# A change to a kernel

A Trainium2 kernel in raw Bass. Each change is traced through the code before it is run; then its result is given, and at the end why.

## The inputs

From the reference program:

~~~python
kernel_name = 'mk_gnn_resnorm_d1_gnn_r8_827ac8'
_drawn_inputs = setup_inputs
def setup_inputs(seed: int=0):
    np.random.seed(seed)
    _w = jnp.asarray
    def _rec_inputs():
        import jax
        import jax.numpy as jnp
        _gk = jax.random.key(seed)
        x = -0.000202 + 1 * jax.random.normal(jax.random.fold_in(_gk, 1), (12500, 64), jnp.float32)
        src = jax.random.randint(jax.random.fold_in(_gk, 2), (200000,), 0, 12500, jnp.int32)
        dst = jnp.minimum((12500 * jax.random.uniform(jax.random.fold_in(_gk, 3), (200000,)) ** 2.0).astype(jnp.int32), 99999)
        _o = jnp.argsort(dst, stable=True)
        src = src[_o]
        dst = dst[_o]
        edge_attr_41 = -0.000138925 + 0.999911 * jax.random.normal(jax.random.fold_in(_gk, 12), (200000, 41), jnp.float32)
        return (x, src, dst, edge_attr_41)
    x, src, dst, edge_attr_41 = _rec_inputs()
    def _L0_gnn_setup():
        import jax, jax.numpy as jnp
        import numpy as np
        N_NODES = 12500
        N_EDGES = 150000
        NODE_F = 64
        EDGE_F = 41
        EPS = 1e-05
        def _bn(x, gamma, beta):
            m = x.mean(axis=0)
            v = x.var(axis=0)
            return gamma * (x - m) * jax.lax.rsqrt(v + EPS) + beta
        key = jax.random.key(seed)
        ks = jax.random.split(key, 12)
        cat = 2 * NODE_F + EDGE_F
        return {'node_feats': jax.random.normal(ks[0], (N_NODES, NODE_F), dtype=jnp.float32), 'edge_feats': jax.random.normal(ks[1], (N_EDGES, EDGE_F), dtype=jnp.float32), 'src': jax.random.randint(ks[2], (N_EDGES,), 0, N_NODES, dtype=jnp.int32), 'dst': jax.random.randint(ks[3], (N_EDGES,), 0, N_NODES, dtype=jnp.int32), 'W1': jax.random.normal(ks[4], (NODE_F, cat), dtype=jnp.float32) / np.sqrt(cat), 'b1': jnp.zeros((NODE_F,), dtype=jnp.float32), 'W2': jax.random.normal(ks[5], (NODE_F, cat), dtype=jnp.float32) / np.sqrt(cat), 'b2': jnp.zeros((NODE_F,), dtype=jnp.float32), 'g1': jnp.ones((NODE_F,), dtype=jnp.float32), 'bt1': jnp.zeros((NODE_F,), dtype=jnp.float32), 'g2': jnp.ones((NODE_F,), dtype=jnp.float32), 'bt2': jnp.zeros((NODE_F,), dtype=jnp.float32), 'g3': jnp.ones((NODE_F,), dtype=jnp.float32), 'bt3': jnp.zeros((NODE_F,), dtype=jnp.float32)}
    _L0_gnn_all = _L0_gnn_setup()
    _L0_gnn_in = {k: v for k, v in _L0_gnn_all.items() if k in ('W1', 'b1', 'W2', 'b2', 'g1', 'bt1', 'g2', 'bt2', 'g3', 'bt3')}
    del _L0_gnn_all
    return {'x': x, 'src': src, 'dst': dst, 'edge_attr_41': edge_attr_41, 'L0_gnn_W1': _L0_gnn_in['W1'], 'L0_gnn_b1': _L0_gnn_in['b1'], 'L0_gnn_W2': _L0_gnn_in['W2'], 'L0_gnn_b2': _L0_gnn_in['b2'], 'L0_gnn_g1': _L0_gnn_in['g1'], 'L0_gnn_bt1': _L0_gnn_in['bt1'], 'L0_gnn_g2': _L0_gnn_in['g2'], 'L0_gnn_bt2': _L0_gnn_in['bt2'], 'L0_gnn_g3': _L0_gnn_in['g3'], 'L0_gnn_bt3': _L0_gnn_in['bt3']}
def setup_inputs(seed=0):
    import zlib
    import numpy as np
    out = dict(_drawn_inputs(seed))
    spreads = {'L0_gnn_b1': (0.0, 2.0),
     'L0_gnn_b2': (0.0, 0.1),
     'L0_gnn_g1': (1.0, 0.6),
     'L0_gnn_bt1': (0.0, 0.8),
     'L0_gnn_g2': (1.0, 0.6),
     'L0_gnn_bt2': (0.0, 2.0),
     'L0_gnn_g3': (1.0, 0.2),
     'L0_gnn_bt3': (0.0, 0.1)}
    factors = {}
    for name, (base, spread) in spreads.items():
        noise = np.random.default_rng([zlib.crc32(name.encode()), seed]).standard_normal(out[name].shape)
        drawn = base * np.exp(spread * noise) if base else spread * noise
        out[name] = jnp.asarray(drawn.astype(out[name].dtype))
    for name, factor in factors.items():
        out[name] = (out[name] * factor).astype(out[name].dtype)
    return out
~~~

## The kernel

This version passes the check below. Parts that the changes do not touch are left out, as marked.

~~~python
import numpy as np
import concourse.bass as bass
from concourse import mybir
from contextlib import ExitStack
F32 = mybir.dt.float32
I32 = mybir.dt.int32
ALU = mybir.AluOpType
ACT = mybir.ActivationFunctionType
AX = mybir.AxisListType
N_NODES, N_EDGES, F, EDGE_F = 12500, 200000, 64, 41
EPS = 1e-5
P = 128
HALF = 512
TILES = HALF // P
GROUPS = N_EDGES // (2 * HALF)
CHUNK = 3
CHUNKS = GROUPS // CHUNK
T_HALF = (N_EDGES - GROUPS * 2 * HALF) // 2
T_P = 80
# ... lines 20 to 22 left out
MAIN = GROUPS * 2 * HALF
NODE_TILES = -(-N_NODES // P)
N_PAD = NODE_TILES * P
WIN = 84
WINDOWS = -(-N_NODES // WIN)
PAIRS = 7
BLOCKS = NODE_TILES // (2 * PAIRS)
PARTS_OF_BLOCK = [slice(0, 4), slice(4, PAIRS)]
E_ROWS = P - WIN
# ... lines 32 to 35 left out
class Halves:
    def __init__(self, half, tile):
        self.half, self.tile, self.tiles = half, tile, half // tile
FULL, RAGGED = Halves(HALF, P), Halves(T_HALF, T_P)
def after(eng, sem, count):
    if isinstance(count, int) and count <= 0:
        return
    eng.wait_ge(sem, count)
# ... lines 44 to 52 left out
class Item:
    def __init__(self, c, slot, turn):
        self.c, self.slot, self.turn = c, slot, turn
        ragged = isinstance(c, int) and c == CHUNKS
        self.size, self.groups = (RAGGED, 1) if ragged else (FULL, CHUNK)
    def cols(self, buf):
        return buf[:] if self.size is FULL else buf[:, 0, 0:self.size.half]
def pipeline(eng, slots, lag, body):
    def step(t, s, turn):
        def back(k):
            c = t - k
            if isinstance(c, int) and not 0 <= c <= CHUNKS:
                return None
            return Item(c, (s - k) % slots, turn + (s - k) // slots)
# ... lines 67 to 75 left out
def build(nc, xt, x_nodes, src_t, src_r, dst_t, dst_r, dst_h, dst_hr, e_main,
          x, w_dst, w_src, w_edges, b1, norms, out):
    ctx = ExitStack()
    with ctx:
        def dram(name, shape, dt=F32):
            return nc.dram_tensor(name, shape, dt, kind="Internal").ap()
        q_table = dram("q_table", [N_PAD, F])
        p_table = dram("p_table", [N_PAD, F])
# ... lines 84 to 88 left out
        near_mem = dram("near_mem", [GROUPS, P, TILES * WIN])
        edge_mem_r = dram("edge_mem_r", [P, T_HALF])
        def keep(name, shape, dt=F32):
            return ctx.enter_context(nc.sbuf_tensor(name, shape, dt))
        def sem(name):
            return ctx.enter_context(nc.semaphore(name))
# ... lines 95 to 107 left out
        iota_row = keep("iota_row", [P, WIN])
# ... lines 109 to 113 left out
        bumps = sem("bumps")
# ... lines 115 to 122 left out
        with stage:
            def sb(name, shape, dt=F32):
                return stage.enter_context(nc.sbuf_tensor(name, shape, dt))
# ... lines 126 to 130 left out
            rows = [sb(f"rows{s}", [P, TILES, 2, F]) for s in range(S)]
            spare = s_all[:, 7:].rearrange("p s k w -> p (s k w)")[:, BLOCKS * PAIRS * P:]
            xg = [spare[:, s * HALF:(s + 1) * HALF] for s in range(2)]
            into_pair = [sb(f"into_z{s}", [P, 2, 2, HALF]) for s in range(2)]
            into_z = [into_pair[s // 2][:, s % 2] for s in range(S)]
            with_w = [sb(f"with_w{s}", [P, 2, F]) for s in range(S)]
            hot = [into_pair[s // 2][0:WIN, s % 2] for s in range(S)]
            e_in = [into_pair[s][WIN:] for s in range(2)]
            q_in = [with_w[s][0:Q_ROWS] for s in range(S)]
            d_in = sb("d_in", [WIN, 2, 2, HALF])
            near_pair = [sb(f"near_one{s}", [P, 2, TILES, WIN]) for s in range(2)]
            base_all = sb("base_all", [P, HALVES])
            z_pair = [sb(f"z_sb{s}", [P, 2, HALF]) for s in range(2)]
            z_sb = [z_pair[s // 2][:, s % 2] for s in range(S)]
            with_w_all = sb("with_w_all", [P, F])
            qw_in = with_w_all[0:WIN]
            w_rows = sb("w_rows", [P, P])
            w_q = sb("w_q", [P, P])
            b1_all = sb("b1_all", [P, F])
# ... lines 150 to 160 left out
            dst_ri = sb("dst_ri", [2, 1, T_HALF], I32)
            dst_rrf = sb("dst_rrf", [2, 1, T_HALF])
            low = sb("low", [D_ROWS, 3, D_HALVES])
            low_r = sb("low_r", [2, 3, 1])
            low_i = sb("low_i", [D_ROWS, D_HALVES], I32)
            low_ri = sb("low_ri", [2, 1], I32)
            reach_row = sb("reach_row", [1, HALVES])
            farthest = sb("farthest", [1, 1])
            iota_p = sb("iota_p", [P, 1])
            win_col = sb("win_col", [P, WINDOWS])
            z_ps = [stage.enter_context(nc.psum_tensor(f"z_ps{s}", [P, HALF], F32)) for s in range(2)]
            xg_ps = [stage.enter_context(nc.psum_tensor(f"xg_ps{s}", [P, HALF], F32)) for s in range(2)]
            node_ps = stage.enter_context(nc.psum_tensor("node_ps", [P, HALF], F32))
# ... lines 174 to 180 stand in the diff
                sem(n) for n in ("tiles_in", "tiles_cast", "places_made", "iota_set", "near_made"))
            near_stored = [sem(f"near_stored{s}") for s in range(2)]
            src_in, dst_in, w_in, w_in2 = sem("src_in"), sem("dst_in"), sem("w_in"), sem("w_in2")
            x_loaded = [sem(f"x_loaded{n}") for n in range(BLOCKS)]
            q_stored = sem("q_stored")
            projected, q_biased = sem("projected"), sem("q_biased")
            p_projected, p_copied, p_stored = sem("p_projected"), sem("p_copied"), sem("p_stored")
            dst_cast, lows, bases_out, bases_in, flag_set = (sem(n) for n in ("dst_cast", "lows", "bases_out", "bases_in", "flag_set"))
            made, masks, prep = sem("made"), sem("masks"), sem("prep")
            loaded = [sem(f"loaded{s}") for s in range(2)]
            d_loaded = sem("d_loaded")
            q_low, q_high = ([sem(f"{n}{s}") for s in range(S)] for n in ("q_low", "q_high"))
            gathered = [sem(f"gathered{s}") for s in range(S)]
            z_stored = [sem(f"z_stored{s}") for s in range(2)]
# ... lines 195 to 200 stand in the diff
            R_SLOT, R_TURN = GROUPS % S, GROUPS // S
            FETCH_AT = (GROUPS // S * S - 32) // 2
            COUNTED = GROUPS // S * S - S
# ... lines 204 to 211 stand in the diff
                sp.dma_start(src_idx[:], src_t).then_inc(src_in, 16)
                sp.dma_start(dst_hi, dst_h).then_inc(dst_in, 16)
                sp.dma_start(dst_ri[:], dst_hr).then_inc(dst_in, 16)
                sp.dma_start(w_q[:], w_dst).then_inc(w_in, 16)
                sp.dma_start(b1_all[:], b1.partition_broadcast(P)).then_inc(w_in, 16)
                for n in range(BLOCKS):
                    sp.dma_start(x_in[n], xt[n]).then_inc(x_loaded[n], 16)
                sp.dma_start(dst_ti, dst_t).then_inc(tiles_in, 16)
                sp.dma_start(dst_tri, dst_r).then_inc(tiles_in, 16)
                sp.wait_ge(dst_cast, 2)
                sp.dma_start(dst_f[:, 0:MAIN].rearrange("a (p w) -> (a p) w", p=D_ROWS),
                             dst_hf.rearrange("p h w -> p (h w)")).then_inc(bases_out, 16)
                sp.dma_start(dst_f[:, MAIN:].rearrange("a (p w) -> (a p) w", p=2), dst_rrf[:, 0, :]).then_inc(bases_out, 16)
# ... lines 225 to 233 left out
                def fetch_ahead(n):
                    c = C_SLOTS + n
                    last = ((c + 1) * CHUNK - 1) // 2
                    for s in range(2):
                        sp.wait_ge(z_stored[s], 16 * ((last - s) // 2 + 1))
# ... lines 239 to 243 left out
                def spread_dst(j):
                    after(sp, hot_ready, j * 2)
                    if isinstance(j, int) and j == PAIRS_OF - 1:
                        sp.dma_start(d_in[:, 0], dst_f[:, j * 4 * HALF:MAIN].rearrange("a (h w) -> a h w", h=2).partition_broadcast(WIN)
                                     ).then_inc(d_loaded, 16)
                        sp.dma_start(d_in[:, 1, :, 0:T_HALF], dst_f[:, MAIN:].rearrange("a (h w) -> a h w", h=2).partition_broadcast(WIN)
                                     ).then_inc(d_loaded, 16)
                    else:
                        sp.dma_start(d_in[:].rearrange("p q h w -> p (q h w)"), dst_f[:, bass.ds(j * 4 * HALF, 4 * HALF)].partition_broadcast(WIN)
                                     ).then_inc(d_loaded, 16)
                def four_bases(i):
                    _, bases = nc.values_load_multi_w_load_instructions(
                        base_s[:, bass.ds(i * 2 * S, 2 * S)], engines=[mybir.EngineType.SP], min_val=0, max_val=N_PAD - WIN,
                        skip_runtime_bounds_check_because="the bases are clipped to this range where they are made")
                    return bases
                def load(j, s, bases, general):
                    if isinstance(j, int) and FETCH_AT <= j and 2 * (j - FETCH_AT) < EARLY + C_SLOTS:
                        fetch_ahead(2 * (j - FETCH_AT))
                        fetch_ahead(2 * (j - FETCH_AT) + 1)
                    if isinstance(j, int) and j == 0:
                        spread_dst(0)
                    if not isinstance(j, int) or j >= 2:
                        store_near(j - 2, s)
                        sp.wait_ge(z_ready, j * 2 - 2)
# ... lines 268 to 271 left out
                    if not isinstance(j, int) or j > 0:
                        spread_dst(j)
                    if general:
                        for q in range(2):
                            with sp.Fori(0, WINDOWS) as w:
                                sp.wait_ge(win_used, (j * 2 + q) * WINDOWS + w + 1)
                                sp.dma_start(qw_in[:], q_table[bass.ds(w * WIN, WIN), :]).then_inc(win_loaded, 16)
# ... lines 279 to 306 left out
            def _(gp):
                def gather(j, g, s, size, table):
                    if s % 2 == 0:
                        gp.wait_ge(idx_ready, j + 1 + (isinstance(j, int) and j == PAIRS_OF - 1))
                        after(gp, z_ready, j * 2 - 2)
                        gp.sem_inc(bumps, 1)
                    for t in range(size.tiles):
                        for h in range(2):
                            j = h * size.tiles + t
                            gp.indirect_dma_start(out=rows[s][0:size.tile, t, h, :], out_offset=None, in_=table,
                                                  in_offset=bass.IndirectOffsetOnAxis(ap=idx[s][0:size.tile, j:j + 1], axis=0)
# ... lines 318 to 320 left out
                gp.iota(iota_row[:], [[1, WIN]], base=0, channel_multiplier=0, allow_small_or_imprecise_dtypes=True).then_inc(made, 1)
                gp.iota(iota_p[:], [[0, 1]], base=0, channel_multiplier=1, allow_small_or_imprecise_dtypes=True).then_inc(made, 1)
                gp.iota(win_col[:], [[WIN, WINDOWS]], base=0, channel_multiplier=1, allow_small_or_imprecise_dtypes=True).then_inc(made, 1)
                for n, (t, off) in enumerate(((ident, 0), (fold, 0), (fold, -F), (fold, F))):
# ... lines 325 to 327 left out
                for g in range(S):
                    gather(g // 2, g, g, FULL, x)
                gp.wait_ge(p_stored, 16 * BLOCKS)
                with gp.Fori(1, R_TURN) as i:
                    for s in range(S):
                        gather(i * 2 + s // 2, i * S + s, s, FULL, p_table)
                for g in range(R_TURN * S, GROUPS):
                    gather(g // 2, g, g % S, FULL, p_table)
                gather(GROUPS // 2, GROUPS, R_SLOT, RAGGED, p_table)
            @blk.tensor
            def _(pe):
                pe.wait_ge(w_in, 32)
                for n in range(BLOCKS):
                    pe.wait_ge(x_loaded[n], 16)
                    for i, part in enumerate(PARTS_OF_BLOCK):
                        after(pe, q_biased, 2 * n + i - 1)
                        for b in range(part.start, part.stop):
                            mm = pe.matmul(q_ps[i][:, b - part.start, :], x_in[n][:, b, :], w_q[:], start=True, stop=True)
                        mm.then_inc(projected, 1)
                pe.wait_ge(w_in2, (4 + S) * 16)
                for n in range(BLOCKS):
                    for i, part in enumerate(PARTS_OF_BLOCK):
                        after(pe, p_copied, 2 * n + i - 1)
                        for b in range(part.start, part.stop):
                            mm = pe.matmul(p_ps[i][:, b - part.start, :], x_in[n][:, b, :], w_rows[:], start=True, stop=True)
                        mm.then_inc(p_projected, 1)
# ... lines 354 to 382 stand in the diff
                    eye = ident[0:size.tile, 0:size.tile]
                    if isinstance(g, int) and g < S:
                        after(pe, xg_ready, g - 1)
                        for t in range(size.tiles):
                            mm = pe.transpose(xg_ps[s % 2][:, t * size.tile:(t + 1) * size.tile], edges(t), eye)
                        mm.then_inc(turned, 1)
# ... lines 389 to 396 stand in the diff
                        group(g, g % S, g // S, FULL, general)
                    with pe.Fori(2, R_TURN) as i:
                        for s in range(S):
                            group(i * S + s, s, i, FULL, general)
                    for g in range(R_TURN * S, GROUPS):
                        group(g, g % S, R_TURN, FULL, general)
                    group(GROUPS, R_SLOT, R_TURN, RAGGED, general)
                    pair_sums(pe, fold, tmp, pair, aggr, paired)
                pe.wait_ge(flag_set, 1)
                spread = pe.value_load(flag[:], min_val=0, max_val=1)
                with pe.If(spread < 1):
                    all_groups(False)
                with pe.Else():
                    pe.sem_inc(win_used, 1)
                    all_groups(True)
            @blk.scalar
            def _(act):
# ... lines 414 to 416 left out
                for s in range(S):
                    act.dma_start(with_w[s][Q_ROWS:], w_edges).then_inc(w_in2, 16)
                act.dma_start(with_w_all[WIN:], w_edges[WIN - Q_ROWS:, 0, :]).then_inc(w_in2, 16)
                q_view, p_view = (table.rearrange("(p n b) f -> n p (b f)", p=P, b=2 * PAIRS) for table in (q_table, p_table))
                for n in range(BLOCKS):
                    act.wait_ge(q_biased, 2 * n + 2)
                    act.dma_start(q_view[n], q_out[n].rearrange("p b f -> p (b f)")).then_inc(q_stored, 16)
                for n in range(BLOCKS):
                    for i, part in enumerate(PARTS_OF_BLOCK):
                        act.wait_ge(p_projected, 2 * n + i + 1)
                        act.activation(p_out[n][:, part, :], p_ps[i][:, 0:part.stop - part.start, :], ACT.Copy).then_inc(p_copied, 1)
                    act.wait_ge(p_copied, 2 * n + 2)
                    act.dma_start(p_view[n], p_out[n].rearrange("p b f -> p (b f)")).then_inc(p_stored, 16)
                def copy_rows(g, s, size):
                    act.wait_ge(turned, g + 1)
# ... lines 432 to 442 stand in the diff
                def four_bases(i):
                    _, bases = nc.values_load_multi_w_load_instructions(
                        base_s[:, bass.ds(i * 2 * S, 2 * S)], engines=[mybir.EngineType.Activation], min_val=0, max_val=N_PAD - WIN,
                        skip_runtime_bounds_check_because="the bases are clipped to this range where they are made")
                    return bases
                def load_q(s, turn, bases):
                    after(act, q_high[s], 16 * turn)
                    act.dma_start(q_in[s][:, 1, :], q_table[bass.ds(bases[2 * s + 1], Q_ROWS), :]).then_inc(q_high[s], 16)
                def four(i):
                    bases = four_bases(i + 1)
                    for s in range(S):
                        g = i * S + s
                        if isinstance(i, int) and i == 0:
                            copy_rows(g, s, FULL)
                        copy_z(g, s, i, FULL)
                        if s % 2 == 1:
                            store_pair(i * 2 + s // 2, s // 2)
                            load_q(s - 1, i + 1, bases)
                            load_q(s, i + 1, bases)
                act.wait_ge(bases_in, 3 * 16)
                act.wait_ge(q_stored, 16 * BLOCKS)
                bases = four_bases(0)
                for s in range(S):
                    load_q(s, 0, bases)
                four(0)
                with act.Fori(1, R_TURN) as i:
                    four(i)
                for g in range(R_TURN * S, GROUPS):
                    copy_z(g, g % S, R_TURN, FULL)
                    if g % 2 == 1:
                        store_pair(g // 2, g // 2 % 2)
                act.wait_ge(z_copied, GROUPS)
                act.dma_start(edge_mem[GROUPS - 1], z_sb[(GROUPS - 1) % S]).then_inc(z_stored[R_SLOT // 2], 16)
                copy_z(GROUPS, R_SLOT, R_TURN, RAGGED)
                act.wait_ge(z_copied, GROUPS + 1)
                act.dma_start(edge_mem_r, z_sb[R_SLOT][:, 0:T_HALF]).then_inc(z_stored[R_SLOT // 2], 16)
                for s in range(S):
                    act.wait_ge(q_high[s], 16 * (R_TURN + 1))
                act.preload_act_table_set("sqrt_and_others")
                for s in range(2):
                    act.wait_ge(z_stored[s], 16 * ((PAIRS_OF - s + 1) // 2 + (s == R_SLOT // 2)))
                act.wait_ge(aggr, 3)
                act.activation(tmp[:, 7:8], tmp[:, 6:7], ACT.Sqrt).then_inc(rooted, 1)
                act.preload_act_table_set("sigmoid_and_others")
            @blk.vector
            def _(v):
                def indices(j, s):
                    if isinstance(j, int) and j == PAIRS_OF - 1:
                        v.tensor_copy(idx[2 * s], src_idx[:, GROUPS - 1, :]).then_inc(idx_ready, 1)
                        v.tensor_copy(idx[2 * s + 1][0:T_P, 0:2 * T_TILES], src_idx_r[:]).then_inc(idx_ready, 1)
# ... lines 493 to 505 left out
                for lo in (low, low_r):
                    v.tensor_scalar(lo[:, 0, :], lo[:, 0, :], float(N_PAD - WIN), None, ALU.min).then_inc(prep, 1)
# ... lines 508 to 512 left out
                v.sem_inc(lows, 1)
                for n in range(BLOCKS):
                    for i, part in enumerate(PARTS_OF_BLOCK):
                        pairs = part.stop - part.start
                        v.wait_ge(projected, 2 * n + i + 1)
                        v.tensor_tensor(q_out[n][:, part, :].rearrange("p b (h f) -> p (b h) f", f=F),
                                        q_ps[i][:, 0:pairs, :].rearrange("p b (h f) -> p (b h) f", f=F),
                                        b1_all[:].rearrange("p (a f) -> p a f", a=1).broadcast_to([P, 2 * pairs, F]), ALU.add).then_inc(q_biased, 1)
# ... lines 521 to 523 left out
                v.tensor_scalar(node_col[:], base_all[:], iota_p[:], None, ALU.add).then_inc(prep, 1)
# ... lines 525 to 541 left out
                def near_of(j, s, turn):
                    if isinstance(j, int) and j == PAIRS_OF - 1:
                        to, places, shape = near_pair[s][:, 0], rel[:, GROUPS - 1:GROUPS, 0:TILES], [P, TILES, WIN]
                        places = places.rearrange("p k (t a) -> p (k t) a", a=1)
                        row = iota_ps.rearrange("p (a n) -> p a n", a=1)
                    else:
                        to, places, shape = near_pair[s][:], rel[:, bass.ds(j * 2, 2), 0:TILES], [P, 2, TILES, WIN]
                        places = places.rearrange("p k (t a) -> p k t a", a=1)
                        row = iota_ps.rearrange("p (a b n) -> p a b n", a=1, b=1)
                    after(v, near_stored[s], 16 * turn)
                    v.tensor_tensor(to, row.broadcast_to(shape), places.broadcast_to(shape), ALU.is_equal).then_inc(near_made, 1)
                def make_hot(g, s, turn, size, general):
                    if s % 2 == 0:
                        v.wait_ge(d_loaded, 32 * turn + 16 * (s // 2) + (32 if isinstance(g, int) and g == GROUPS - 1 else 16))
                    if not general:
                        shape = [WIN, 2, size.half]
                        v.tensor_tensor(hot[s][:, :, 0:size.half], d_in[:, s % 2, :, 0:size.half],
                                        node_col[0:WIN, bass.ds(g * 2, 2)].rearrange("p (h a) -> p h a", a=1).broadcast_to(shape),
                                        ALU.is_equal).then_inc(hot_ready, 1)
                    else:
                        v.sem_inc(bumps, 1)
                        with v.Fori(0, WINDOWS) as k:
                            v.wait_ge(win_used, g * WINDOWS + k + 1)
                            for h in range(2):
                                hots = v.tensor_scalar(hot[s][:, h, 0:size.half], d_in[:, s % 2, h, 0:size.half],
                                                       win_col[0:WIN, bass.ds(k, 1)], None, ALU.is_equal)
                            hots.then_inc(win_hot, 1)
                        v.wait_ge(win_hot, g * WINDOWS + WINDOWS)
                        v.sem_inc(hot_ready, 1)
                def group(g, s, turn, size, general):
                    if isinstance(g, int) and g + 1 == GROUPS:
                        make_hot(GROUPS, R_SLOT, R_TURN, RAGGED, general)
                    elif size is FULL:
                        make_hot(g + 1, (s + 1) % S, turn + (s + 1) // S, FULL, general)
# ... lines 576 to 581 stand in the diff
                        near_of(turn * 2 + s // 2, s // 2, turn)
                    elif isinstance(g, int) and g == GROUPS - 1:
                        near_of(PAIRS_OF - 1, s // 2, turn)
                def all_groups(general):
                    make_hot(0, 0, 0, FULL, general)
                    for g in range(S):
                        group(g, g, 0, FULL, general)
                    with v.Fori(1, GROUPS // S - 1) as i:
                        for s in range(S):
                            group(i * S + s, s, i, FULL, general)
                    v.wait_ge(z_counted, COUNTED)
                    v.bn_aggr(tmp[:, 10:12], stats[:, 0:COUNTED, :]).then_inc(summed_up, 1)
                    v.wait_ge(summed_up, 1)
                    v.tensor_scalar(summary[:, 0:1], tmp[:, 10:11], 0.0, float(COUNTED * HALF), ALU.mult, ALU.add).then_inc(summed_up, 1)
                    v.tensor_copy(summary[:, 1:2], tmp[:, 10:11]).then_inc(summed_up, 1)
                    v.tensor_scalar(summary[:, 2:3], tmp[:, 11:12], float(COUNTED * HALF), None, ALU.mult).then_inc(summed_up, 1)
                    for g in range(COUNTED, GROUPS):
                        group(g, g % S, g // S, FULL, general)
                    group(GROUPS, R_SLOT, R_TURN, RAGGED, general)
                    v.wait_ge(summed_up, 4)
                    norm_coefficients(v, late_stats, z_counted, GROUPS + 1, gb[:, 0:1], gb[:, 1:2], bn1,
# ... lines 603 to 612 left out
        with stage:
            def sb(name, shape, dt=F32):
                return stage.enter_context(nc.sbuf_tensor(name, shape, dt))
# ... lines 616 to 619 left out
            z_loaded = [sem(f"z_loaded{s}") for s in range(S)]
            r_loaded, gated, s_counted, s_kept = sem("r_loaded"), sem("gated"), sem("s_counted"), sem("s_kept")
            aggr, paired, rooted, bn2_steps = sem("aggr2"), sem("paired2"), sem("rooted2"), sem("bn2_steps")
# ... lines 623 to 625 left out
            ones_set, high_steps, high_set, highs = (sem(n) for n in ("ones_set", "high_steps", "high_set", "highs"))
            MAIN_CHUNKS = CHUNKS - S - EARLY
            def in_order(eng, body):
                rounds(eng, MAIN_CHUNKS, S, lambda n, s, turn: body(n, n + S + EARLY, s, turn))
                for c in range(S):
                    body(MAIN_CHUNKS + c, c, c, -(-(MAIN_CHUNKS - c) // S))
            def last_in_slot(n, c):
                if isinstance(c, int) and c < S:
# ... lines 634 to 637 left out
            def _(sp):
                def load(n, c, s, turn):
                    if isinstance(n, int) and n < S:
                        return
                    after(sp, s_counted, EARLY + last_in_slot(n, c) + 1)
# ... lines 643 to 650 left out
            def _(act):
                for n in range(EARLY):
                    act.activation(early[n], early[n], ACT.Sigmoid, scale=bn1[:, 0:1], bias=bn1[:, 1:2]).then_inc(gated, 1)
                def gate(n, c, s, turn):
                    after(act, z_loaded[s], 16 * turn)
# ... lines 656 to 669 left out
            def _(v):
# ... lines 671 to 675 left out
                def count(n, c, s, turn):
# ... lines 677 to 685 left out
                v.tensor_tensor(high[:, 0:1], bn2[:, 0:1], bn2[:, 1:2], ALU.add).then_inc(high_steps, 1)
# ... lines 687 to 691 left out
                v.tensor_tensor(high_count[:], pair_ps[0:1, 2:3], beyond[:], ALU.add).then_inc(high_steps, 1)
# ... lines 693 to 705 left out
        with stage:
            def sb(name, shape, dt=F32):
                return stage.enter_context(nc.sbuf_tensor(name, shape, dt))
            H, BATCH, KEPT = 6, 6, C_SLOTS + EARLY
            h_buf = [sb(f"h_buf{s}", [P, CHUNK, HALF]) for s in range(H)]
            h_rows = [sb(f"h_rows{s}", [P, CHUNK, TILES, P]) for s in range(2)]
            near = [sb(f"near{s}", [P, CHUNK * 2 * TILES, WIN]) for s in range(2)]
# ... lines 713 to 715 left out
            near_loaded = [sem(f"near_loaded{s}") for s in range(2)]
            win_start = sb("win_start", [P, WINDOWS])
            win_rel = sb("win_rel", [P, 2 * TILES])
            turn_ps = [stage.enter_context(nc.psum_tensor(f"turn_ps{s}", [P, TILES, P], F32)) for s in range(4)]
            sum_ps = [stage.enter_context(nc.psum_tensor(f"sum_ps{s}", [P, 512], F32)) for s in range(CHUNK)]
            iota_ps = stage.enter_context(nc.psum_tensor("iota_ps", [P, 512], F32))
            iota_set = sem("iota_set3")
            z_loaded = [sem(f"z_loaded3{s}") for s in range(S)]
            gated = sem("gated3")
            cleared, raised, capped, logged, lined, maxed, h_ready = (
                sem(n) for n in ("cleared", "raised", "capped", "logged", "lined", "maxed", "h_ready"))
            h_turned, rows_ready, near_ready, summed, rel_made, win_near, win_summed, win_added = (
                sem(n) for n in ("h_turned", "rows_ready", "near_ready", "summed", "rel_made", "win_near", "win_summed", "win_added"))
            def turn_of(m, k):
                return turn_ps[(m.slot * CHUNK + k) % 4]
            def here(m):
                return isinstance(m.c, int) and m.c < S
            def ready(m):
                return isinstance(m.c, int) and m.c < KEPT
# ... lines 735 to 743 left out
            def _(sp):
                def step(back, general):
                    m = back(0)
                    if m and not here(m):
                        after(sp, h_ready, m.c - S + 1)
                        sp.dma_start(m.cols(s_in[m.slot]), chunk_of(m.c) if m.size is FULL else edge_mem_r).then_inc(z_loaded[m.slot], 16)
                    m = back(S)
                    if m and m.size is FULL and not general:
                        after(sp, summed, (m.c - 1) * CHUNK)
# ... lines 753 to 756 left out
            def _(act):
                def gate(m):
                    act.wait_ge(z_loaded[m.slot], 16 * m.turn)
                    act.activation(m.cols(s_in[m.slot]), m.cols(s_in[m.slot]), ACT.Sigmoid, scale=bn1[:, 0:1], bias=bn1[:, 1:2]).then_inc(gated, 1)
                def step(back, general):
# ... lines 762 to 770 left out
                    if m := back(0):
                        if not ready(m):
                            act.wait_ge(gated, m.c - KEPT + 1)
                        elif not here(m):
                            act.wait_ge(z_loaded[m.slot], 16 * m.turn)
                        after(act, h_turned, (m.c - H + 1) * CHUNK)
                        act.activation(m.cols(h_buf[m.slot % H]), m.cols(s_in[m.slot]), ACT.Exp, scale=bn2[:, 0:1], bias=bn2[:, 1:2]).then_inc(raised, 1)
                        if general:
                            after(act, maxed, m.c)
# ... lines 780 to 783 left out
            def _(gp):
                gp.iota(win_start[:], [[WIN, WINDOWS]], base=0, channel_multiplier=0, allow_small_or_imprecise_dtypes=True).then_inc(cleared, 1)
# ... lines 786 to 791 left out
            def _(pe):
                def window_sums(m, k, hots):
                    n = m.size
                    for t in range(n.tiles):
                        for h in range(2):
                            mm = pe.matmul(sum_ps[k][h * F:(h + 1) * F, 0:WIN], h_rows[m.slot % 2][0:n.tile, k, t, h * F:(h + 1) * F],
                                           hots[0:n.tile, h * n.tiles + t, :], start=(t == 0), stop=(t == n.tiles - 1))
                    return mm
                def step(back, general):
                    if m := back(2):
                        pe.wait_ge(h_ready, m.c + 1)
                        for k in range(m.groups):
                            after(pe, rows_ready, m.c * CHUNK + k - 3)
                            for t in range(m.size.tiles):
                                mm = pe.transpose(turn_of(m, k)[0:m.size.tile, t, :], h_buf[m.slot % H][:, k, t * m.size.tile:(t + 1) * m.size.tile], ident[:])
                            mm.then_inc(h_turned, 1)
                    if m := back(3):
                        if not general:
                            pe.wait_ge(near_ready, m.c + 1)
                            if m.size is FULL:
                                pe.wait_ge(near_loaded[m.slot % 2], 16 * (m.turn * (S // 2) + m.slot // 2 + 1))
                        for k in range(m.groups):
                            g = m.c * CHUNK + k
                            pe.wait_ge(rows_ready, g + 1)
                            if not general:
                                after(pe, win_added, g - CHUNK + 1)
                                window_sums(m, k, near[m.slot % 2][:, 2 * TILES * k:2 * TILES * (k + 1)]).then_inc(summed, 1)
                            else:
                                pe.sem_inc(bumps, 1)
                                with pe.Fori(0, WINDOWS) as w:
                                    pe.wait_ge(win_near, g * WINDOWS + w + 1)
                                    window_sums(m, k, near_w).then_inc(win_summed, 1)
                                pe.wait_ge(win_summed, (g + 1) * WINDOWS)
                                pe.sem_inc(summed, 1)
                by_path(pe, 3, step)
            @blk.vector
            def _(v):
                def equal(hots, places):
                    shape = list(hots.shape)
                    n = len(shape) - 2
                    row, at = iota_ps[0:shape[0], 0:WIN], places
# ... lines 833 to 835 left out
                def dst_of(m, table, table_r, k):
                    if m.size is RAGGED:
                        return table_r[:]
                    return table[:, bass.ds(m.c * CHUNK + k, 1), :].rearrange("p g j -> p (g j)")
                def add(m, k, h, base):
                    lanes = agg[h * F:(h + 1) * F, bass.ds(base, WIN)]
                    return v.tensor_tensor(lanes, lanes, sum_ps[k][h * F:(h + 1) * F, 0:WIN], ALU.add)
                def copy_group(m, k):
                    if m and k < m.groups:
                        g = m.c * CHUNK + k
                        v.wait_ge(h_turned, g + 1)
                        after(v, summed, g - 2 * CHUNK + 1)
                        at = (slice(0, m.size.tile), slice(0, m.size.tiles))
# ... lines 849 to 852 left out
                def add_group(m, k, bases):
                    if m and k < m.groups:
                        g = m.c * CHUNK + k
                        v.wait_ge(summed, g + 1)
                        after(v, win_added, g)
                        add(m, k, 0, bases[2 * k])
                        add(m, k, 1, bases[2 * k + 1]).then_inc(win_added, 1)
                def bases_of(m):
                    row = base_c[:, m.c, 0:2 * m.groups]
                    _, bases = nc.values_load_multi_w_load_instructions(
                        row, engines=[mybir.EngineType.DVE], min_val=0, max_val=N_PAD - WIN,
                        skip_runtime_bounds_check_because="the bases are clipped to this range where they are made")
                    return bases
                def all_plain():
# ... lines 867 to 869 left out
                    for t in range(CHUNKS + 4):
# ... lines 871 to 876 left out
                        if m := hots:
                            after(v, summed, (m.c - 1) * CHUNK)
                            if m.size is RAGGED:
# ... lines 880 to 885 left out
                def step_general(back):
# ... lines 887 to 891 left out
                    if m := back(3):
                        part = win_rel[0:m.size.tile, 0:2 * m.size.tiles]
                        for k in range(m.groups):
                            g = m.c * CHUNK + k
                            with v.Fori(0, WINDOWS) as w:
                                v.wait_ge(win_added, g * WINDOWS + w + 1)
                                v.tensor_scalar(part, dst_of(m, dst_tf, dst_rf, k), win_start[0:m.size.tile, bass.ds(w, 1)],
                                                None, ALU.subtract).then_inc(rel_made, 1)
                                v.wait_ge(rel_made, g * WINDOWS + w + 1)
                                equal(near_w[0:m.size.tile, 0:2 * m.size.tiles, :], part).then_inc(win_near, 1)
                                v.wait_ge(win_summed, g * WINDOWS + w + 1)
                                add(m, k, 0, w * WIN)
                                add(m, k, 1, w * WIN).then_inc(win_added, 1)
# ... lines 905 to 908 left out
                v.tensor_copy(iota_ps[:, 0:WIN], iota_row[:]).then_inc(iota_set, 1)
# ... lines 910 to 913 left out
                with v.Else():
                    v.sem_inc(win_added, 1)
# ... lines 916 to 919 left out
        with stage:
            def sb(name, shape, dt=F32):
                return stage.enter_context(nc.sbuf_tensor(name, shape, dt))
            S, V = 4, 3
            N_HALF = N_NODES // 2
            COLS = 500
            PARTS = [slice(c, min(c + COLS, N_HALF)) for c in range(0, N_HALF, COLS)]
# ... lines 927 to 940 left out
            y_ps = [stage.enter_context(nc.psum_tensor(f"y_ps{s}", [P, 512], F32)) for s in range(S)]
            var_ps = [stage.enter_context(nc.psum_tensor(f"var_ps{s}", [P, 512], F32)) for s in range(V)]
            pair_ps = stage.enter_context(nc.psum_tensor("pair_ps4", [P, 512], F32))
            x_in4, folded, f_copied, f_counted, aggr, paired, rooted, bn3_steps = (
                sem(n) for n in ("x_in4", "folded", "f_copied", "f_counted", "aggr3", "paired3", "rooted3", "bn3_steps"))
            averages, centres, scaled, shift_summed, shift_set = (
                sem(n) for n in ("averages", "centres", "scaled", "shift_summed", "shift_set"))
            centred, squared, averaged, logged, inverted, inv_squared, multiplied, divided, refined, normed, stored = (
                sem(n) for n in ("centred", "squared", "averaged", "logged3", "inverted", "inv_squared", "multiplied",
# ... lines 950 to 961 left out
            def _(gp):
# ... lines 963 to 965 left out
                for h in range(2):
                    lanes = slice(h * F, (h + 1) * F)
                    gp.memset(average[lanes, lanes], 1.0 / F).then_inc(averages, 1)
# ... lines 969 to 971 left out
                gp.tensor_tensor(centre_x[:], centre[:], centre[:], ALU.add).then_inc(centres, 1)
# ... lines 973 to 976 left out
                for n in range(N):
                    part = inv_dev[n % S][:, 0:width(n)]
                    gp.wait_ge(inverted, n + 1)
                    after(gp, normed, n - V + 1)
                    gp.tensor_tensor(refine[n % V][:, 0:width(n)], part, part, ALU.mult).then_inc(inv_squared, 1)
# ... lines 982 to 985 left out
            def _(pe):
                for n in range(N):
                    after(pe, f_counted, n - S + 1)
                    after(pe, f_copied, n - S + 1)
                    for h in range(2):
                        mm = pe.matmul(y_ps[n % S][h * F:(h + 1) * F, 0:width(n)], fold[:, 0:F],
                                       agg[:, h * N_HALF + PARTS[n].start:h * N_HALF + PARTS[n].stop], start=True, stop=True)
                    mm.then_inc(folded, 1)
# ... lines 994 to 1000 left out
                def variance(n):
                    pe.wait_ge(squared, n + 1)
                    after(pe, multiplied, n - V + 1)
                    pe.matmul(var_ps[n % V][:, 0:width(n)], average[:], square[n % S][:, 0:width(n)], start=True, stop=True).then_inc(averaged, 1)
                for n in range(N):
                    after(pe, divided, n - S + 1)
# ... lines 1007 to 1012 left out
            def _(act):
                for n in range(N):
                    act.wait_ge(folded, n + 1)
                    act.wait_ge(f_counted, n + 1)
                    act.activation(total[:, PARTS[n]], y_ps[n % S][:, 0:width(n)], ACT.Copy).then_inc(f_copied, 1)
# ... lines 1018 to 1022 left out
                def invert(n):
                    part = inv_dev[n % S][:, 0:width(n)]
                    act.wait_ge(averaged, n + 1)
                    after(act, divided, n - S + 1)
                    act.activation(part, var_ps[n % V][:, 0:width(n)], ACT.Ln, bias=eps[:]).then_inc(logged, 1)
                    act.wait_ge(logged, n + 1)
                    act.activation(part, part, ACT.Exp, scale=-0.5).then_inc(inverted, 1)
                for n in range(N):
                    act.wait_ge(centred, n + 1)
                    after(act, averaged, n - S + 1)
# ... lines 1033 to 1037 left out
            def _(v):
# ... lines 1039 to 1048 left out
                for n in range(N):
                    part = refine[n % V][:, 0:width(n)]
                    v.wait_ge(inv_squared, n + 1)
                    v.scalar_tensor_tensor(part, var_ps[n % V][:, 0:width(n)], eps[:], part, ALU.add, ALU.mult).then_inc(multiplied, 1)
                    v.scalar_tensor_tensor(y[:, PARTS[n]], y_ps[n % S][:, 0:width(n)], shift[:], inv_dev[n % S][:, 0:width(n)],
                                           ALU.add, ALU.mult).then_inc(divided, 1)
                    v.wait_ge(multiplied, n + 1)
                    v.tensor_scalar(part, part, -0.5, 1.5, ALU.mult, ALU.add).then_inc(refined, 1)
# ... lines 1057 to 1061 left out
def norm_coefficients(v, stats, counted, count, gamma, beta, coef, tmp, pair, aggr, paired, rooted, steps):
# ... lines 1063 to 1069 left out
    v.sem_inc(aggr, 1)
# ... lines 1071 to 1074 left out
    step(v.tensor_tensor(tmp[:, 4:5], tmp[:, 1:2], tmp[:, 3:4], ALU.add))
    v.sem_inc(aggr, 1)
    v.wait_ge(paired, 2)
    step(v.tensor_scalar(tmp[:, 6:7], pair[:, 1:2], 0.5, EPS, ALU.mult, ALU.add))
    v.sem_inc(aggr, 1)
# ... lines 1080 to 1084 left out
def kernel(**inputs):
# ... lines 1086 to 1090 left out
    x_pad = np.zeros((N_PAD, F), x.dtype)
    x_pad[:N_NODES] = x
    xt = x_pad.reshape(P, BLOCKS, PAIRS, 2, F).transpose(1, 3, 4, 2, 0).reshape(BLOCKS, P, PAIRS, P)
# ... lines 1094 to 1101 left out
    for n in range(2):
        part = e[:MAIN].reshape(GROUPS, 2, HALF, EDGE_F)[n::2].transpose(0, 3, 1, 2)
        by_group[:len(part), n, :EDGE_F] = part
# ... lines 1105 to 1129 left out
~~~

## The check

Each version is built for the chip and then run in the instruction-level simulator with its race detector on. The run must end, and the outputs must be finite and agree with the reference within bounds. A version can fail by a data race, a semaphore race, a deadlock, NaN or inf, wrong values, a read of memory that it has not written, or a refusal by the build. The simulator fills memory that was never written with NaN and refuses most reads of bytes that still belong to an earlier tile.

## Change 1, to the kernel above

~~~diff
--- before.py
+++ after.py
@@ -174,7 +174,6 @@
             node_col = node_ps[:, 0:HALVES]
             q_ps = [stage.enter_context(nc.psum_tensor(f"q_ps{s}", [P, 4, 2 * F], F32)) for s in range(2)]
             p_ps = [z_ps[s][:].rearrange("p (b w) -> p b w", b=4) for s in range(2)]
-            z_four = z_ps + xg_ps
             pair = q_ps[0][:, 0, :]
             iota_ps = q_ps[1][:].rearrange("p b w -> p (b w)")[:, 0:WIN]
             tiles_in, tiles_cast, places_made, iota_set, near_made = (
@@ -195,6 +194,7 @@
             idx_ready, turned, xg_ready, hot_ready = (
                 sem(n) for n in ("idx_ready", "turned", "xg_ready", "hot_ready"))
             z_ready, z_copied, z_counted = sem("z_ready"), sem("z_copied"), sem("z_counted")
+            e_ready, e_copied = sem("e_ready"), sem("e_copied")
             z_ahead = sem("z_ahead")
             win_loaded, win_hot, win_used = sem("win_loaded"), sem("win_hot"), sem("win_used")
             aggr, paired, rooted, bn1_steps = sem("aggr"), sem("paired"), sem("rooted"), sem("bn1_steps")
@@ -204,8 +204,6 @@
             summary = stats[:, COUNTED - 1, 3:6]
             late_stats = stats[:].rearrange("p g k -> p (g k)")[:, COUNTED * 6 - 3:]
             summed_up = sem("summed_up")
-            def z_of(g, s):
-                return z_ps[s % 2] if isinstance(g, int) and g < S else z_four[s]
             blk = stage.enter_context(nc.Block())
             @blk.sync
             def _(sp):
@@ -354,29 +352,32 @@
                 pe.wait_ge(p_copied, 2 * BLOCKS)
                 pe.wait_ge(made, 3)
                 pe.wait_ge(masks, 6)
-                def window(to, s, w, which, height, first):
+                def window(to, s, w, which, height, first, last):
                     for h in range(2):
-                        mm = pe.matmul(to[h * F:(h + 1) * F, 0:w], which(h)[0:height], into_z[s][0:height, h, 0:w], start=first, stop=False)
+                        mm = pe.matmul(to[h * F:(h + 1) * F, 0:w], which(h)[0:height], into_z[s][0:height, h, 0:w], start=first, stop=last)
                     return mm
                 def group(g, s, turn, size, general):
                     w = size.half
-                    to = z_of(g, s)
-                    after(pe, z_copied, g - 1 if isinstance(g, int) and (g < S or g < 2 * S and s < 2) else g - S + 1)
+                    to = z_ps[s % 2]
+                    alone = not (isinstance(g, int) and g < S)
+                    after(pe, e_copied, g - 1)
                     if s % 2 == 0:
                         pe.wait_ge(loaded[s // 2], 16 * turn + 16)
                     if not general:
                         pe.wait_ge(q_low[s], 16 * turn + 16)
                         pe.wait_ge(q_high[s], 16 * turn + 16)
                         pe.wait_ge(hot_ready, g + 1)
-                        window(to, s, w, lambda h: with_w[s][:, h, :], P, True)
+                        window(to, s, w, lambda h: with_w[s][:, h, :], P, True, alone).then_inc(e_ready, 1)
                     else:
                         pe.wait_ge(win_loaded, (g * WINDOWS + 1) * 16)
                         pe.wait_ge(win_hot, g * WINDOWS + 1)
-                        window(to, s, w, lambda h: with_w_all, P, True).then_inc(win_used, 1)
+                        window(to, s, w, lambda h: with_w_all, P, True, False).then_inc(win_used, 1)
                         with pe.Fori(1, WINDOWS) as k:
                             pe.wait_ge(win_loaded, (g * WINDOWS + k + 1) * 16)
                             pe.wait_ge(win_hot, g * WINDOWS + k + 1)
-                            window(to, s, w, lambda h: with_w_all, WIN, False).then_inc(win_used, 1)
+                            window(to, s, w, lambda h: with_w_all, WIN, False, False).then_inc(win_used, 1)
+                        pe.wait_ge(win_used, (g + 1) * WINDOWS + 1)
+                        pe.sem_inc(e_ready, 1)
                     pe.wait_ge(gathered[s], turn * 2 * TILES * 16 + 2 * size.tiles * 16)
                     def edges(t):
                         return rows[s][0:size.tile, t, :, :].rearrange("p h f -> p (h f)")
@@ -389,8 +390,9 @@
                         pe.wait_ge(xg_ready, g + 1)
                         mm = pe.matmul(to[:, 0:w], w_rows[:], xg[s % 2][:, 0:w], start=False, stop=True)
                     else:
+                        after(pe, z_copied, g - 1)
                         for t in range(size.tiles):
-                            mm = pe.matmul(to[:, t * size.tile:(t + 1) * size.tile], edges(t), eye, start=False, stop=(t == size.tiles - 1))
+                            mm = pe.transpose(xg_ps[s % 2][:, t * size.tile:(t + 1) * size.tile], edges(t), eye)
                     mm.then_inc(z_ready, 1)
                 def all_groups(general):
                     for g in range(2 * S):
@@ -432,11 +434,11 @@
                     after(act, z_ready, g - 1)
                     act.activation(xg[s % 2][:, 0:size.half], xg_ps[s % 2][:, 0:size.half], ACT.Copy).then_inc(xg_ready, 1)
                 def copy_z(g, s, turn, size):
-                    act.wait_ge(z_ready, g + 1)
+                    act.wait_ge(z_ready if isinstance(g, int) and g < S else e_ready, g + 1)
                     after(act, z_counted, g - S + 1)
                     if s % 2 == 0:
                         after(act, z_stored[s // 2], 16 * turn)
-                    act.activation(z_sb[s][:, 0:size.half], z_of(g, s)[:, 0:size.half], ACT.Copy).then_inc(z_copied, 1)
+                    act.activation(z_sb[s][:, 0:size.half], z_ps[s % 2][:, 0:size.half], ACT.Copy).then_inc(e_copied, 1)
                 def store_pair(j, s):
                     act.wait_ge(z_copied, j * 2 + 2)
                     act.dma_start(edge_mem[bass.ds(j * 2, 2)].rearrange("k p w -> p k w"), z_pair[s][:]).then_inc(z_stored[s], 16)
@@ -576,6 +578,13 @@
                     if s % 2 == 1 and not (isinstance(g, int) and g + S > GROUPS):
                         v.wait_ge(z_ready, g + 1)
                         indices(turn * 2 + s // 2 + 2, s // 2)
+                    v.wait_ge(e_copied, g + 1)
+                    z, part = z_sb[s][:, 0:size.half], slice(0, size.half)
+                    if isinstance(g, int) and g < S:
+                        v.sem_inc(z_copied, 1)
+                    else:
+                        v.wait_ge(z_ready, g + 1)
+                        v.tensor_tensor(z, z, xg_ps[s % 2][:, part], ALU.add).then_inc(z_copied, 1)
                     v.wait_ge(z_copied, g + 1)
                     v.bn_stats(stats[:, bass.ds(g, 1), :].rearrange("p a k -> p (a k)"), z_sb[s][:, 0:size.half]).then_inc(z_counted, 1)
                     if s % 2 == 1 and size is FULL:
~~~

### Trace

1. The hunks, in order.
 - Hunk 1 drops `z_four = z_ps + xg_ps`.
 - Hunk 2 adds the semaphores `e_ready` and `e_copied`.
 - Hunk 3 drops `z_of`.
 - Hunk 4 (tensor) gives `window` a `last` argument, puts every group in `z_ps[s % 2]`, waits on `e_copied`, and increments `e_ready`.
 - Hunk 5 (tensor) waits on `z_copied` and replaces the gathered-edge matmuls by transposes into `xg_ps[s % 2]`.
 - Hunk 6 (scalar) makes `copy_z` wait on `e_ready`, or on `z_ready` for g < S; it reads `z_ps[s % 2]` and increments `e_copied`.
 - Hunk 7 (vector) adds `xg_ps` into `z_sb` and raises `z_copied`.

2. Numbers. GROUPS = 195, T_HALF = 160, T_P = 80. The line that sets S is left out; four slots fit `z_four` (two plus two banks) and `z_pair[s // 2]`, so S = 4. Then R_SLOT = 3, R_TURN = 48, COUNTED = 188. No printed line still uses `z_four` or `z_of`. By the count of the printed declarations, roughly 150 semaphores exist against the 256 on the core, of which some are reserved, so two more likely fit. No SBUF or PSUM tensor is added.

3. First trips, g = 0 to 3. Does the accumulation stay intact? `alone` is False, so `window(..., True, alone)` opens both 64-partition halves with start and leaves stop off. The x transposes go to `xg_ps`, another bank. Then `pe.matmul(to[:, 0:w], w_rows[:], xg[s % 2][:, 0:w], start=False, stop=True)` adds into the same columns of `z_ps`. Scalar waits on `z_ready` for g < S, so it does not copy the half sum that `e_ready` marks. Closed by `act.wait_ge(z_ready if isinstance(g, int) and g < S else e_ready, g + 1)`.

4. Can tensor overwrite `z_ps` too early? At g = 2 it writes `z_ps[0]`, last used by g = 0. `after(pe, e_copied, g - 1)` asks for 1, which is scalar's copy of group 0. At g = 100 it asks for 99, the copy of group 98, same bank. At g = 195 it asks for 194, the copy of group 193, bank 1. g = 0 and 1 need no wait: `pe.wait_ge(p_copied, 2 * BLOCKS)` covers the `p_ps` alias. While scalar reads g, tensor can write only g + 1, in the other bank. The bank collision that the Trainium skill's PSUM page describes does not arise here.

5. The same for `xg_ps`. At g = 4, bank `xg_ps[0]` was last read by scalar's `copy_rows` of g = 2. Tensor passed `pe.wait_ge(xg_ready, g + 1)` at g = 3, value 4, so that read is over. The same wait covers g = 5. At g = 6, `after(pe, z_copied, g - 1)` asks for 5, which is vector's add of group 4, the reader of that bank. At g = 195 it asks for 194, the add of 193. Bank held correctly.

6. Is the `z_copied` count consistent when two kinds of increment feed it? For g = 0 to 3 vector does `v.sem_inc(z_copied, 1)` behind `v.wait_ge(e_copied, g + 1)`; from g = 4 the add increments it. Both are on vector, and `v.wait_ge(z_copied, g + 1)` stands between groups. A sequencer increment is not a completion signal for an engine instruction, as the Trainium skill states; but here the only producer to be covered is scalar's activation, whose own completion raised `e_copied`. So value g + 1 always means group g is complete. Scalar no longer increments `z_copied` at all.

7. `e_ready` when g >= S: the increment rides on the second half's matmul. Matmuls complete in program order by the Trainium skill, so both halves are in PSUM. stop is True as `alone` is True. Scalar's copy then sees the whole edge, q and hot product. In the general branch `win_used` starts at 1, so `(g + 1) * WINDOWS + 1` is exactly the value after the last window. There stop stays False for g >= S; the Trainium skill says that stop has no effect on hardware, which leaves open whether the simulator accepts scalar's read of that bank. Is that branch run? Sorted dst spans about 64 nodes per 512 edges at the dense end's opposite extreme (2 × 12500 × 512/200000), with a deviation near 3, below WIN = 84. The lines that set `flag` are left out, but the inputs suit the plain path.

8. The transposes. `pe.transpose(xg_ps[s % 2][:, t * size.tile:(t + 1) * size.tile], edges(t), eye)`: full size takes [128, 128] to columns 0..511 in four pieces, the form already used for g < S. Ragged: [80, 128] with an 80 × 80 identity gives [128, 80] at columns 0 and 80, filling 0..159, exactly what vector reads with `slice(0, 160)`. Output is fp32 in PSUM and nothing accumulates. `z_ready` rides on the last one. The gathered rows of g >= S come from `p_table`, already projected, so adding the transpose is the same sum as before.

9. The new add, `v.tensor_tensor(z, z, xg_ps[s % 2][:, part], ALU.add)`: one input in SBUF, one in PSUM, output SBUF fp32, legal for vector. It waits `e_copied >= g + 1` for z and `z_ready >= g + 1` for the bank. `bn_stats` follows behind `z_copied >= g + 1`, so the same-engine read after write has its wait.

10. Reuse of `z_sb[s]`. Scalar's write of g waits `z_counted >= g - 3`, so group g - 4's statistics were taken. On even slots it waits `z_stored[s // 2] >= 16 * turn`; the odd slot follows in the same queue, after the store of both halves. At g = 194 (slot 2, turn 48) pairs 1, 3, ..., 95 give 48 stores. Group 195 goes to slot 3, while the single-group DMA reads slot 2. Stores now wait `z_copied >= j * 2 + 2`, meaning vector's adds, so the added sum is stored. The last two stores wait 195 and 196.

11. A new dependence: scalar blocks in `store_pair` on vector. Can it cycle? After g odd, scalar needs vector's group g. That runs `make_hot(g + 1)`, needing SP's `spread_dst((g + 1) / 2)`, which needs `hot_ready >= g + 1`, already made in vector's group g - 1. SP's load before it needs `z_ready >= g - 1` and the near tile of group g - 2. Tensor's group g needs `e_copied >= g - 1` and `q_high` from the previous turn's `load_q`, both earlier. At g = 5: tensor needs e_copied 4 and z_copied 4; vector reached group 3, scalar copied 3. Nothing waits on scalar's later work. The lines between `wait_ge(z_ready, j * 2 - 2)` and `spread_dst(j)` are left out.

12. Would `fetch_ahead` stall with stores later than before? It begins at j = FETCH_AT = 80 with chunk `C_SLOTS + n`, whose groups were stored many pairs earlier unless C_SLOTS were very large; it rises six groups per pair. C_SLOTS is not printed, but the margin at j = 80 is over a hundred groups for small slot counts.

13. Old protections that leaned on `z_copied`. `make_hot(g + 1)` overwrites slot g - 3 and relied on vector having waited for z of group g - 1. Now vector's add waits `z_ready >= g`, and for g <= S scalar's copy did, so tensor has finished those reads. `load_q` rewrites `with_w[s]` after `store_pair`, whose `z_copied` value still implies `z_ready`. Row buffers remain under `after(gp, z_ready, j * 2 - 2)`, and z_ready now rides on the last transpose reading them.

14. Weighing. Every bank and slot handover has a wait, and the first-four and ragged cases both line up. The riskiest new access is vector's read of `xg_ps` against tensor's next transpose into that bank, closed by `after(pe, z_copied, g - 1)`. The remaining doubt lies in the omitted lines and in the longer scalar–vector wait chain. The forecast is a pass.

Verdict before the run: it passes the check (chance of passing: 87 in 100).

### Result

The version passed the check.

## Why change 1 passed

A near version was refused by the build:

~~~text
AssertionError: tensor_tensor: in0 and in1 cannot both be in PSUM; an instruction reads at most one non-scalar input from PSUM (copy one to SBUF first)
  line 475, in build: @blk.vector
  line 604, in _: all_groups(False)
  line 587, in all_groups: group(i * S + s, s, i, FULL, general)
  line 574, in group: v.tensor_tensor(z, z_ps[s % 2][:, part], xg_ps[s % 2][:, part], ALU.add).then_inc(z_copied, 1)
~~~

From that version to this one (the hunks that bear on the fault; 5 others are left out):

~~~diff
--- before.py
+++ after.py
@@ -360,5 +361,5 @@
                     to = z_ps[s % 2]
                     alone = not (isinstance(g, int) and g < S)
-                    after(pe, z_copied, g - 1)
+                    after(pe, e_copied, g - 1)
                     if s % 2 == 0:
                         pe.wait_ge(loaded[s // 2], 16 * turn + 16)
@@ -367,5 +368,5 @@
                         pe.wait_ge(q_high[s], 16 * turn + 16)
                         pe.wait_ge(hot_ready, g + 1)
-                        window(to, s, w, lambda h: with_w[s][:, h, :], P, True, alone)
+                        window(to, s, w, lambda h: with_w[s][:, h, :], P, True, alone).then_inc(e_ready, 1)
                     else:
                         pe.wait_ge(win_loaded, (g * WINDOWS + 1) * 16)
@@ -430,4 +434,10 @@
                     after(act, z_ready, g - 1)
                     act.activation(xg[s % 2][:, 0:size.half], xg_ps[s % 2][:, 0:size.half], ACT.Copy).then_inc(xg_ready, 1)
+                def copy_z(g, s, turn, size):
+                    act.wait_ge(z_ready if isinstance(g, int) and g < S else e_ready, g + 1)
+                    after(act, z_counted, g - S + 1)
+                    if s % 2 == 0:
+                        after(act, z_stored[s // 2], 16 * turn)
+                    act.activation(z_sb[s][:, 0:size.half], z_ps[s % 2][:, 0:size.half], ACT.Copy).then_inc(e_copied, 1)
                 def store_pair(j, s):
                     act.wait_ge(z_copied, j * 2 + 2)
@@ -565,12 +579,11 @@
                         v.wait_ge(z_ready, g + 1)
                         indices(turn * 2 + s // 2 + 2, s // 2)
-                    v.wait_ge(z_ready, g + 1)
-                    if s % 2 == 0:
-                        after(v, z_stored[s // 2], 16 * turn)
+                    v.wait_ge(e_copied, g + 1)
                     z, part = z_sb[s][:, 0:size.half], slice(0, size.half)
                     if isinstance(g, int) and g < S:
-                        v.tensor_copy(z, z_ps[s % 2][:, part]).then_inc(z_copied, 1)
+                        v.sem_inc(z_copied, 1)
                     else:
-                        v.tensor_tensor(z, z_ps[s % 2][:, part], xg_ps[s % 2][:, part], ALU.add).then_inc(z_copied, 1)
+                        v.wait_ge(z_ready, g + 1)
+                        v.tensor_tensor(z, z, xg_ps[s % 2][:, part], ALU.add).then_inc(z_copied, 1)
                     v.wait_ge(z_copied, g + 1)
                     v.bn_stats(stats[:, bass.ds(g, 1), :].rearrange("p a k -> p (a k)"), z_sb[s][:, 0:size.half]).then_inc(z_counted, 1)
~~~

The easiest place to break was the sum of two PSUM banks: the edge part in `z_ps` and the transposed rows in `xg_ps`. The near version gave both to one instruction, `v.tensor_tensor(z, z_ps[s % 2][:, part], xg_ps[s % 2][:, part], ALU.add)`. The build refused it: "in0 and in1 cannot both be in PSUM". That rule is in the message; the Trainium skill's PSUM page agrees that a vector instruction takes at most one tensor input from PSUM, and says a second is read as zeros with no error (not run here).

In this version `copy_z` on scalar first moves `z_ps[s % 2]` into `z_sb[s]` and raises `e_copied`. Vector then runs `v.tensor_tensor(z, z, xg_ps[s % 2][:, part], ALU.add)`, with one SBUF and one PSUM input.

The split needs its own order, and has it. Tensor marks the finished edge part with `.then_inc(e_ready, 1)`. Scalar waits for it, or for `z_ready` when g < S, because those groups still add into `z_ps`. Vector waits `v.wait_ge(e_copied, g + 1)` and `v.wait_ge(z_ready, g + 1)` before adding. Tensor reuses a `z_ps` bank only behind `after(pe, e_copied, g - 1)`.

On a chip. No chip run of this version is shown, and a pass in the simulator leaves that open.

The trace in hindsight. The forecast was right. Step 9 decided it: it checked that the add has one input in SBUF and one in PSUM, which is the point on which the near version was refused. Steps 3, 4, 5 and 10 close the order around it. 

Step 2 inferred S = 4 and estimated the semaphore total. Step 7 judged the path from the inputs, because the `flag` lines are left out. Step 11 left some SP lines open, and step 12 assumed a small C_SLOTS. The pass settles in the simulator that the longer scalar–vector chain and the later stores do not stall the run; the general path's execution stays unshown.

To carry over. When a vector instruction combines two matmul or transpose results, check that at most one tensor input lies in PSUM. If one is first copied to SBUF, check that the copy and the second result each have a semaphore wait before the add, and that bank reuse waits for the copy.
